# A change to a kernel

A Trainium2 kernel in raw Bass for eight cores. Each change is traced through the code before it is run; then its result is given, and at the end why.

## The reference

~~~python
import numpy as np
import jax
import jax.numpy as jnp
def _softmax(x, axis=-1):
    return jax.nn.softmax(x, axis=axis)
def _gelu(x):
    return jax.nn.gelu(x, approximate=True)
def _silu(x):
    return jax.nn.silu(x)
def _sigmoid(x):
    return jax.nn.sigmoid(x)
def _layernorm(x, axis=-1, eps=1e-5):
    m = jnp.mean(x, axis=axis, keepdims=True)
    v = jnp.var(x, axis=axis, keepdims=True)
    return (x - m) / jnp.sqrt(v + eps)
def _scatter_add(tgt, idx, src, axis=0):
    return tgt.at[idx].add(src)
def _segment_sum(src, seg, n):
    return jax.ops.segment_sum(src, seg, n)
kernel_name = 'mk_seq_preln_d1_jaxref_2048_3bf881'
def setup_inputs(seed: int = 0):
    np.random.seed(seed)
    _w = jnp.asarray
    def _L0_attn_setup():
        import jax, jax.numpy as jnp
        import numpy as np
        HIDDEN = 2048
        NUM_HEADS = 16
        HEAD_DIM = HIDDEN // NUM_HEADS
        RANK = 64
        BATCH = 1
        SEQ = 2048
        key = jax.random.key(seed)
        k1, k2, k3, k4, k5 = jax.random.split(key, 5)
        s_in = 0.02
        return {'hidden_states': jax.random.normal(k1, (BATCH, SEQ, HIDDEN), jnp.float32), 'Wq': jax.random.normal(k2, (RANK, HIDDEN), jnp.float32) * s_in, 'Wk': jax.random.normal(k3, (RANK, HIDDEN), jnp.float32) * s_in, 'Wv': jax.random.normal(k4, (HIDDEN, HIDDEN), jnp.float32) * s_in, 'Wo': jax.random.normal(k5, (HIDDEN, HIDDEN), jnp.float32) * s_in}
    _L0_attn_in = _L0_attn_setup()
    def _L0_ffn_setup():
        import jax, jax.numpy as jnp
        import numpy as np
        B, S, D, H = (4, 2048, 2048, 8192)
        def fwht(x):
            orig_shape = x.shape
            n = orig_shape[-1]
            x = x.reshape(-1, n)
            h = 1
            while h < n:
                xb = x.reshape(-1, n // (2 * h), 2, h)
                a = xb[:, :, 0, :]
                b = xb[:, :, 1, :]
                x = jnp.stack([a + b, a - b], axis=2).reshape(-1, n)
                h *= 2
            scale = jnp.asarray(1.0 / np.sqrt(n), dtype=x.dtype)
            return (x * scale).reshape(orig_shape)
        key = jax.random.key(seed)
        kx, k1, k2, k3 = jax.random.split(key, 4)
        x = jax.random.normal(kx, (B, S, D), dtype=jnp.float32)
        W1 = jax.random.normal(k1, (H, D), dtype=jnp.float32) * (1.0 / np.sqrt(D))
        W2 = jax.random.normal(k2, (D, H), dtype=jnp.float32) * (1.0 / np.sqrt(H))
        W3 = jax.random.normal(k3, (H, D), dtype=jnp.float32) * (1.0 / np.sqrt(D))
        return {'x': x, 'W1': W1, 'W2': W2, 'W3': W3}
    _L0_ffn_in = _L0_ffn_setup()
    _d = {
        "L0_attn_hidden_states": _L0_attn_in["hidden_states"],
        "L0_attn_Wq": _L0_attn_in["Wq"],
        "L0_attn_Wk": _L0_attn_in["Wk"],
        "L0_attn_Wv": _L0_attn_in["Wv"],
        "L0_attn_Wo": _L0_attn_in["Wo"],
        "L0_ffn_W1": _L0_ffn_in["W1"],
        "L0_ffn_W2": _L0_ffn_in["W2"],
        "L0_ffn_W3": _L0_ffn_in["W3"],
    }
    _x0 = _d["L0_attn_hidden_states"]
    _d["L0_attn_hidden_states"] = jax.random.normal(jax.random.fold_in(jax.random.key(seed), 1), (2, 4096, 2048), dtype=_x0.dtype)
    del _x0
    return _d
def reference(L0_attn_hidden_states, L0_attn_Wq, L0_attn_Wk, L0_attn_Wv, L0_attn_Wo, L0_ffn_W1, L0_ffn_W2, L0_ffn_W3):
    def _L0_attn_ref(hidden_states, Wq, Wk, Wv, Wo):
        import jax, jax.numpy as jnp
        import numpy as np
        HIDDEN = 2048
        NUM_HEADS = 16
        HEAD_DIM = HIDDEN // NUM_HEADS
        RANK = 64
        BATCH = 1
        SEQ = 2048
        b, s, _ = hidden_states.shape
        qf = hidden_states @ Wq.T
        kf = hidden_states @ Wk.T
        head_f = jnp.ones((NUM_HEADS, RANK), hidden_states.dtype)
        scores = jnp.einsum('hr,bir,bjr->bhij', head_f, qf, kf)
        attn = jax.nn.softmax(scores.astype(jnp.float32), axis=-1).astype(hidden_states.dtype)
        v = (hidden_states @ Wv.T).reshape(b, s, NUM_HEADS, HEAD_DIM).transpose(0, 2, 1, 3)
        out = jnp.einsum('bhij,bhjd->bhid', attn, v)
        out = out.transpose(0, 2, 1, 3).reshape(b, s, HIDDEN)
        return out @ Wo.T
    def _L0_ffn_ref(x, W1, W2, W3):
        import jax, jax.numpy as jnp
        import numpy as np
        B, S, D, H = (4, 2048, 2048, 8192)
        def fwht(x):
            orig_shape = x.shape
            n = orig_shape[-1]
            x = x.reshape(-1, n)
            h = 1
            while h < n:
                xb = x.reshape(-1, n // (2 * h), 2, h)
                a = xb[:, :, 0, :]
                b = xb[:, :, 1, :]
                x = jnp.stack([a + b, a - b], axis=2).reshape(-1, n)
                h *= 2
            scale = jnp.asarray(1.0 / np.sqrt(n), dtype=x.dtype)
            return (x * scale).reshape(orig_shape)
        up_gate = jnp.einsum('bsd,hd->bsh', x, W1)
        up_lin = jnp.einsum('bsd,hd->bsh', x, W3)
        hidden = jax.nn.silu(up_gate) * up_lin
        hidden = fwht(hidden)
        out = jnp.einsum('bsh,dh->bsd', hidden, W2)
        return out
    x = L0_attn_hidden_states
    x = x + _L0_attn_ref(_layernorm(x, axis=-1), L0_attn_Wq, L0_attn_Wk, L0_attn_Wv, L0_attn_Wo)
    x = x + _L0_ffn_ref(_layernorm(x, axis=-1), L0_ffn_W1, L0_ffn_W2, L0_ffn_W3)
    return x
~~~

## The kernel

This version passes the check below.

~~~python
import numpy as np
import ml_dtypes
import concourse.bass as bass
import concourse.mybir as mybir
from concourse.bass_utils import run_bass_kernel_spmd
from contextlib import ExitStack
F32 = mybir.dt.float32
BF16 = mybir.dt.bfloat16
U8 = mybir.dt.uint8
AF = mybir.ActivationFunctionType
ALU = mybir.AluOpType
AX = mybir.AxisListType.X
D = 2048
S = 4096
HD = 8192
NJ = S // 128
NG = NJ // 4
OWN = 1024
NI = OWN // 128
NA = HD // 128
EPS = 1e-5
FWHT_SCALE = 1.0 / float(np.sqrt(HD))
KB = 1024
UNITS = [(0, 0), (1, 0), (0, 1), (1, 1)] + [(a, tt) for a in range(2, NA) for tt in range(2)]
UNIT_OF = {at: u for u, at in enumerate(UNITS)}
def build_program():
    nc = bass.Bass("TRN2", target_bir_lowering=False)
    xT = nc.dram_tensor("xT", [NJ, 128, D], F32, kind="ExternalInput").ap()
    wqkH = nc.dram_tensor("wqkH", [128, 16 * 128], F32, kind="ExternalInput").ap()
    wvH = nc.dram_tensor("wvH", [16, 128, 16 * 128], F32, kind="ExternalInput").ap()
    woH = nc.dram_tensor("woH", [4, 128, 4 * D], F32, kind="ExternalInput").ap()
    w1H = nc.dram_tensor("w1H", [NA, 128, 16 * 128], F32, kind="ExternalInput").ap()
    w3H = nc.dram_tensor("w3H", [NA, 128, 16 * 128], F32, kind="ExternalInput").ap()
    w2H = nc.dram_tensor("w2H", [64, 128, 4 * 512], F32, kind="ExternalInput").ap()
    h128_in = nc.dram_tensor("h128", [128, 128], BF16, kind="ExternalInput").ap()
    h64p_in = nc.dram_tensor("h64p", [128, 128], BF16, kind="ExternalInput").ap()
    idt_in = nc.dram_tensor("idt", [128, 128], BF16, kind="ExternalInput").ap()
    out = nc.dram_tensor("out", [OWN, D], F32, kind="ExternalOutput").ap()
    x2_dram = nc.dram_tensor("x2_scratch", [OWN, D], F32, kind="Internal").ap()
    es = ExitStack()
    with es:
        def sb(name, shape, dtype):
            return es.enter_context(nc.sbuf_tensor(name, shape, dtype))
        def sem(name):
            return es.enter_context(nc.semaphore(name))
        def sems(name, n):
            return [sem(f"{name}{i}") for i in range(n)]
        idt = sb("idt_t", [128, 128], BF16)
        h128 = sb("h128_t", [128, 128], BF16)
        h64p = sb("h64p_t", [128, 128], BF16)
        onesf = sb("onesf", [128, 1], F32)
        eps_t = sb("eps_t", [128, 1], F32)
        bn = [sb(f"bn{i}", [128, 4, 6], F32) for i in range(2)]
        mv = sb("mv", [128, NJ, 2], F32)
        lnv = sb("lnv", [128, NJ], F32)
        rstd = sb("rstd", [128, NJ], F32)
        nmr = sb("nmr", [128, NJ], F32)
        mx = sb("mx", [128, 8, NG], F32)
        m_col = sb("m_col", [128, 8], F32)
        m_bf = sb("m_bf", [128, 8], BF16)
        linv = sb("linv", [128, 8], F32)
        pacc = sb("pacc", [128, 512], F32)
        ar = sb("arena", [128, 202 * KB], U8)
        R0, R1, R2, R3 = 0, 128 * KB, 160 * KB, 192 * KB
        def carve(off, dtype, *shape):
            nb = int(np.prod(shape)) * mybir.dt.size(dtype)
            ap = ar[:, off:off + nb].bitcast(dtype)
            if len(shape) == 2:
                ap = ap.rearrange("p (c t) -> p c t", c=shape[0], t=shape[1])
            if len(shape) == 3:
                ap = ap.rearrange("p (b c t) -> p b c t", b=shape[0], c=shape[1], t=shape[2])
            return ap
        y_tok = carve(R0, BF16, 4, NJ, 512)
        wo_sb = carve(R0, BF16, 16, D)
        u_sb = carve(R0 + 64 * KB, BF16, 16, OWN)
        y2n = [carve(R0 + (96 + 4 * i) * KB, BF16, 16, 128) for i in range(2)]
        xb = [carve(R0 + (104 + 8 * i) * KB, F32, 4, 512) for i in range(3)]
        hp = carve(R0, BF16, 64, OWN)
        pt = carve(R1, BF16, NJ, 512)
        wqk = carve(R1, BF16, 16, 128)
        y2 = carve(R1, BF16, 16, OWN)
        yT = [carve(R2 + 16 * KB * i, BF16, 16, 512) for i in range(2)]
        z_sb = carve(R2, BF16, 16, OWN)
        w1_sb = [carve(R2 + 8 * KB * i, BF16, 16, 128) for i in range(4)]
        w3_sb = [carve(R2 + 8 * KB * i + 4 * KB, BF16, 16, 128) for i in range(4)]
        w2_sb = [carve(R2 + 4 * KB * i if i < 8 else R1 + 4 * KB * (i - 8), BF16, 4, 512)
                 for i in range(16)]
        kf = carve(R3, BF16, S)
        qf = carve(R3 + 8 * KB, BF16, OWN)
        wv_sb = [carve(R3, BF16, 16, 128), carve(R3 + 4 * KB, BF16, 16, 128),
                 carve(R0 + 96 * KB, BF16, 16, 128), carve(R0 + 100 * KB, BF16, 16, 128)]
        sg = [carve(R3 + KB * i, BF16, 512) for i in range(4)]
        h1s = [carve(R3 + 4 * KB + 2 * KB * i, BF16, OWN) for i in range(2)]
        x3 = [carve(R3 + 2 * KB * i, F32, 512) for i in range(4)]
        pair = [es.enter_context(nc.psum_tensor(f"pp{i}", [128, 1024], F32)) for i in range(4)]
        bank = [pair[i // 2][:, (i % 2) * 512:(i % 2 + 1) * 512] for i in range(8)]
        bank_t = [b.bitcast(BF16).rearrange("p (c t) -> p c t", c=8, t=128) for b in bank]
        bank_bf = [b.bitcast(BF16) for b in bank]
        s_cst = sem("s_cst")
        s_idt = sem("s_idt")
        s_wqk = sem("s_wqk")
        s_x = sems("s_xld", NJ)
        s_bn = sem("s_bn")
        s_mv = sem("s_mv")
        s_rs = sem("s_rs")
        s_nmr = sem("s_nmr")
        s_nmD = sem("s_nmD")
        s_nmA = sem("s_nmA")
        s_T = sem("s_T")
        s_Te = sem("s_Te")
        s_K = sem("s_K")
        s_kf = sem("s_kf")
        s_S = sem("s_S")
        s_rm = sem("s_rm")
        s_mb = sem("s_mb")
        s_tr = sem("s_tr")
        s_aug = sem("s_aug")
        s_ST = sem("s_ST")
        s_exp = sem("s_exp")
        s_ay = sem("s_ay")
        s_z = sem("s_z")
        s_lred = sem("s_lred")
        s_l = sem("s_l")
        s_linv = sem("s_linv")
        s_wv = sems("s_wv", 4)
        s_v = sem("s_v")
        s_u = sem("s_u")
        s_wo = sems("s_wo", 4)
        s_wom = sem("s_wom")
        s_xb = sems("s_xb", 3)
        s_x2 = sem("s_x2")
        s_bn2 = sem("s_bn2")
        s_mv2 = sem("s_mv2")
        s_rs2 = sem("s_rs2")
        s_y2n = sem("s_y2n")
        s_xst = sems("s_xst", 3)
        s_T2 = sem("s_T2")
        s_y2e = sem("s_y2e")
        s_w1 = sems("s_w1_", 4)
        s_w3 = sems("s_w3_", 4)
        s_g = sem("s_g")
        s_lm = sem("s_lm")
        s_silu = sem("s_silu")
        s_hid = sem("s_hid")
        s_h = sem("s_h")
        s_h1e = sem("s_h1e")
        s_sc = sems("s_sc", 2)
        s_h64 = sem("s_h64")
        s_h2e = sem("s_h2e")
        s_w2 = sems("s_w2_", 16)
        s_w2m = sem("s_w2m")
        s_dn = sem("s_dn")
        s_x2l = sems("s_x2l", 4)
        s_x3 = sem("s_x3")
        s_out = sems("s_out", 4)
        N_CST = 3
        def kf_count(g):
            return g + 1 + min(g + 1, 2)
        def pool_program(e):
            def load_x(jc):
                e.dma_start(out=y_tok[:, :, jc, :],
                            in_=xT[jc, :, :].rearrange("p (b t) -> p b t", b=4, t=512)).then_inc(s_x[jc], 16)
            for jc in range(4):
                load_x(jc)
            e.dma_start(out=wqk.rearrange("p c q -> p (c q)"), in_=wqkH[:, :]).then_inc(s_wqk, 16)
            for jc in range(4, NJ):
                load_x(jc)
            def load_wv(i):
                e.dma_start(out=wv_sb[i % 4].rearrange("p c q -> p (c q)"),
                            in_=wvH[i, :, :]).then_inc(s_wv[i % 4], 16)
            def load_wo(q):
                e.dma_start(out=wo_sb[:, 4 * q:4 * q + 4, :].rearrange("p c o -> p (c o)"),
                            in_=woH[q, :, :]).then_inc(s_wo[q], 16)
            e.wait_ge(s_ST, 32)
            load_wv(0)
            load_wv(1)
            e.wait_ge(s_ay, 20)
            load_wo(0)
            load_wo(1)
            e.wait_ge(s_ay, 24)
            load_wo(2)
            load_wo(3)
            e.wait_ge(s_ay, 32)
            load_wv(2)
            load_wv(3)
            for i in range(4, 16):
                e.wait_ge(s_v, i - 3)
                load_wv(i)
            for a in range(NA):
                if a == 0:
                    e.wait_ge(s_v, 16)
                if a >= 4:
                    e.wait_ge(s_g, UNIT_OF[a - 4, 1] + 1)
                e.dma_start(out=w1_sb[a % 4].rearrange("p c q -> p (c q)"),
                            in_=w1H[a, :, :]).then_inc(s_w1[a % 4], 16)
                if a >= 4:
                    e.wait_ge(s_lm, UNIT_OF[a - 4, 1] + 1)
                e.dma_start(out=w3_sb[a % 4].rearrange("p c q -> p (c q)"),
                            in_=w3H[a, :, :]).then_inc(s_w3[a % 4], 16)
            for q in range(64):
                if q < 8:
                    if q % 2 == 0:
                        e.wait_ge(s_g, UNIT_OF[60 + q // 2, 1] + 1)
                    else:
                        e.wait_ge(s_lm, UNIT_OF[60 + q // 2, 1] + 1)
                elif q < 16:
                    e.wait_ge(s_lm, 128)
                else:
                    ob, bq = divmod(q, 16)
                    e.wait_ge(s_w2m, (2 * ob - 1) * 16 + bq + 1)
                e.dma_start(out=w2_sb[q % 16].rearrange("p c o -> p (c o)"),
                            in_=w2H[q, :, :]).then_inc(s_w2[q % 16], 16)
        def sp_program(e):
            e.dma_start(out=idt[:, :], in_=idt_in[:, :]).then_inc(s_idt, 16)
            e.dma_start(out=h128[:, :], in_=h128_in[:, :]).then_inc(s_idt, 16)
            e.dma_start(out=h64p[:, :], in_=h64p_in[:, :]).then_inc(s_idt, 16)
            def load_xb(ic):
                e.dma_start(out=xb[ic % 3].rearrange("p b t -> p (b t)"),
                            in_=xT[ic, :, :]).then_inc(s_xb[ic % 3], 16)
            e.wait_ge(s_ay, 32)
            for ic in range(3):
                load_xb(ic)
            for ic in range(NI):
                e.wait_ge(s_x2, 4 * ic + 4)
                e.dma_start(out=x2_dram[ic * 128:(ic + 1) * 128, :],
                            in_=xb[ic % 3].rearrange("p b t -> p (b t)")).then_inc(s_xst[ic % 3], 16)
                if ic + 3 < NI:
                    e.wait_ge(s_xst[ic % 3], 16 * (ic // 3 + 1))
                    e.wait_ge(s_y2n, ic + 1)
                    load_xb(ic + 3)
            e.wait_ge(s_xst[0], 48)
            e.wait_ge(s_xst[1], 48)
            e.wait_ge(s_xst[2], 32)
            e.wait_ge(s_wom, 32)
            e.wait_ge(s_y2n, NI)
            e.wait_ge(s_T2, 2 * NI)
            for a in range(NA):
                e.wait_ge(s_h1e, UNIT_OF[a, 1] + 1)
                for s in range(2):
                    e.dma_start(out=hp[s * 64 + a:s * 64 + a + 1, :, :],
                                in_=h1s[a % 2][s * 64:(s + 1) * 64, :]).then_inc(s_sc[a % 2], 16)
            e.wait_ge(s_sc[0], 32 * 32)
            e.wait_ge(s_sc[1], 32 * 32)
            e.wait_ge(s_h, 128)
            for n in range(32):
                p, tc = divmod(n, 4)
                ob, tg = divmod(p, 2)
                tch = tg * 4 + tc
                if n >= 4:
                    e.wait_ge(s_out[n % 4], 16 * (n // 4))
                e.dma_start(out=x3[n % 4],
                            in_=x2_dram[tch * 128:(tch + 1) * 128,
                                        ob * 512:(ob + 1) * 512]).then_inc(s_x2l[n % 4], 16)
            for k in range(4):
                e.wait_ge(s_out[k], 16 * 8)
        def act_program(e):
            def rs(jc):
                e.wait_ge(s_mv, jc + 1)
                e.activation(lnv[:, jc:jc + 1], mv[:, jc, 1:2], AF.Ln, bias=eps_t[:, :]).then_inc(s_rs, 1)
                e.wait_ge(s_rs, 2 * jc + 1)
                e.activation(rstd[:, jc:jc + 1], lnv[:, jc:jc + 1], AF.Exp, scale=-0.5).then_inc(s_rs, 1)
            def norm_act(jc):
                e.wait_ge(s_nmr, jc // 2 + 1)
                yv = y_tok[:, :, jc, :]
                e.activation(yv, yv, AF.Identity, bias=nmr[:, jc:jc + 1],
                             scale=rstd[:, jc:jc + 1]).then_inc(s_nmA, 1)
            def t_evict(jc):
                g, j4 = divmod(jc, 4)
                if g >= 2 and j4 == 0:
                    e.wait_ge(s_K, g - 1)
                for h in range(2):
                    n = 2 * jc + h
                    e.wait_ge(s_T, n + 1)
                    e.copy(yT[g % 2][:, 8 * h:8 * h + 8, j4 * 128:(j4 + 1) * 128],
                           bank_t[n % 4]).then_inc(s_Te, 1)
            def kf_evict(g):
                e.wait_ge(s_K, g + 1)
                if g < 2:
                    e.copy(qf[0:64, g * 512:(g + 1) * 512], bank[4][0:64, :]).then_inc(s_kf, 1)
                e.copy(kf[0:64, g * 512:(g + 1) * 512], bank[4][64:128, :]).then_inc(s_kf, 1)
            e.wait_ge(s_cst, N_CST)
            for jc in range(NJ):
                rs(jc)
                if jc >= 1 and (jc - 1) % 2 == 1:
                    norm_act(jc - 1)
                if jc >= 2:
                    t_evict(jc - 2)
                if jc % 4 == 2 and jc >= 4:
                    kf_evict(jc // 4 - 1)
            norm_act(NJ - 1)
            t_evict(NJ - 2)
            t_evict(NJ - 1)
            kf_evict(NG - 1)
            for hf in range(2):
                if hf == 1:
                    e.wait_ge(s_ay, 16)
                    e.wait_ge(s_lred, 8)
                for jp in range(16):
                    e.wait_ge(s_ST, 16 * hf + jp + 1)
                    e.activation(pt[:, 2 * jp:2 * jp + 2, :], pair[jp % 2][:, :],
                                 AF.Exp).then_inc(s_exp, 1)
                for dc in range(16):
                    e.wait_ge(s_ay, 16 * hf + dc + 1)
                    b = 4 + dc if dc < 4 else dc % 4
                    e.copy(z_sb[:, dc, hf * 512:(hf + 1) * 512], bank[b]).then_inc(s_z, 1)
            for i in range(16):
                e.wait_ge(s_v, i + 1)
                e.copy(u_sb[:, i, :], pair[i % 4][:, :]).then_inc(s_u, 1)
            def rs2(ic):
                e.wait_ge(s_mv2, ic + 1)
                e.activation(lnv[:, ic:ic + 1], mv[:, ic, 1:2], AF.Ln, bias=eps_t[:, :]).then_inc(s_rs2, 1)
                e.wait_ge(s_rs2, 2 * ic + 1)
                e.activation(rstd[:, ic:ic + 1], lnv[:, ic:ic + 1], AF.Exp, scale=-0.5).then_inc(s_rs2, 1)
            def y2_evict(ic):
                for h in range(2):
                    e.wait_ge(s_T2, 2 * ic + h + 1)
                    e.copy(y2[:, 8 * h:8 * h + 8, ic * 128:(ic + 1) * 128],
                           bank_t[6 + h]).then_inc(s_y2e, 1)
            rs2(0)
            for ic in range(1, NI):
                y2_evict(ic - 1)
                rs2(ic)
            def silu(u):
                e.wait_ge(s_g, u + 1)
                if u >= 4:
                    e.wait_ge(s_h, u - 3)
                e.activation(sg[u % 4], bank[u % 2], AF.Silu).then_inc(s_silu, 1)
            def h1_evict(u):
                a, tt = UNITS[u]
                e.wait_ge(s_h, u + 1)
                if a >= 2 and tt == 0:
                    e.wait_ge(s_sc[a % 2], 32 * (a // 2))
                e.copy(h1s[a % 2][:, tt * 512:(tt + 1) * 512], bank[4 + u % 2]).then_inc(s_h1e, 1)
            silu(0)
            y2_evict(NI - 1)
            for u in range(1, 128):
                silu(u)
                h1_evict(u - 1)
            h1_evict(127)
            for b in range(64):
                e.wait_ge(s_h64, b + 1)
                e.activation(hp[:, b, :], pair[2 + b % 2][:, :], AF.Copy,
                             scale=FWHT_SCALE).then_inc(s_h2e, 1)
            for n in range(32):
                p, tc = divmod(n, 4)
                ob, tg = divmod(p, 2)
                tch = tg * 4 + tc
                e.wait_ge(s_x3, n + 1)
                e.dma_start(out=out[tch * 128:(tch + 1) * 128, ob * 512:(ob + 1) * 512],
                            in_=x3[n % 4]).then_inc(s_out[n % 4], 16)
        def dve_program(e):
            e.memset(onesf[:, :], 1.0).then_inc(s_cst, 1)
            e.memset(eps_t[:, :], EPS).then_inc(s_cst, 1)
            e.memset(kf[64:65, :], 1.0).then_inc(s_cst, 1)
            def stats(jc):
                e.wait_ge(s_x[jc], 16)
                for b in range(4):
                    e.bn_stats(bn[jc % 2][:, b, :], y_tok[:, b, jc, :]).then_inc(s_bn, 1)
                e.wait_ge(s_bn, 4 * jc + 4)
                e.bn_aggr(mv[:, jc, :], bn[jc % 2][:, :, :]).then_inc(s_mv, 1)
            def norm(jc):
                e.wait_ge(s_rs, 2 * jc + 2)
                if jc % 2 == 0:
                    yv = y_tok[:, :, jc, :]
                    e.tensor_scalar(yv, yv, mv[:, jc, 0:1], rstd[:, jc:jc + 1],
                                    ALU.subtract, ALU.mult).then_inc(s_nmD, 1)
                else:
                    e.scalar_tensor_tensor(nmr[:, jc:jc + 1], mv[:, jc, 0:1], -1.0,
                                           rstd[:, jc:jc + 1], ALU.mult, ALU.mult).then_inc(s_nmr, 1)
            def row_max(n, ic, g, b):
                e.wait_ge(s_S, n + 1)
                e.reduce_max(mx[:, ic, g:g + 1], bank[b], axis=AX).then_inc(s_rm, 1)
            def max_row(hf, b):
                e.wait_ge(s_rm, 32 * hf + 32)
                e.reduce_max(m_col[:, 4 * hf:4 * hf + 4], mx[:, 4 * hf:4 * hf + 4, :],
                             axis=AX).then_inc(s_mb, 1)
                e.wait_ge(s_mb, 2 * hf + 1)
                e.tensor_copy(m_bf[:, 4 * hf:4 * hf + 4], m_col[:, 4 * hf:4 * hf + 4]).then_inc(s_mb, 1)
                e.wait_ge(s_tr, hf + 1)
                e.tensor_scalar_mul(qf[64:65, hf * 512:(hf + 1) * 512], bank_bf[b][0:1, 0:512],
                                    -1.0).then_inc(s_aug, 1)
            def l_reduce(hf, k):
                e.wait_ge(s_exp, 16 * hf + 16)
                if hf == 1:
                    e.wait_ge(s_l, 1)
                e.reduce_sum(pacc[:, 64 * k:64 * k + 64],
                             pt[:, :, 64 * k:64 * k + 64].rearrange("p j i -> p i j"),
                             axis=AX).then_inc(s_lred, 1)
            def l_inverse(hf):
                e.wait_ge(s_l, hf + 1)
                e.reciprocal(linv[:, 4 * hf:4 * hf + 4], bank[4][:, 0:4]).then_inc(s_linv, 1)
            for jc in range(NJ):
                stats(jc)
                if jc >= 1:
                    norm(jc - 1)
                if jc % 4 == 3 and jc >= 4:
                    for ic in range(4):
                        n = 4 * (jc // 4 - 1) + ic
                        row_max(n, ic, jc // 4 - 1, 5 + n % 3)
            norm(NJ - 1)
            for ic in range(4):
                n = 4 * (NG - 1) + ic
                row_max(n, ic, NG - 1, 5 + n % 3)
            max_row(0, 4)
            for k in range(8):
                for m in range(4 * k, 4 * k + 4):
                    row_max(32 + m, 4 + m // 8, m % 8, 4 + m % 4)
                l_reduce(0, k)
            max_row(1, 5)
            l_inverse(0)
            for k in range(8):
                l_reduce(1, k)
            l_inverse(1)
            def norm2(ic):
                e.wait_ge(s_rs2, 2 * ic + 2)
                if ic >= 2:
                    e.wait_ge(s_T2, 2 * (ic - 2) + 2)
                e.tensor_scalar(y2n[ic % 2].rearrange("p c t -> p (c t)"),
                                xb[ic % 3].rearrange("p b t -> p (b t)"),
                                mv[:, ic, 0:1], rstd[:, ic:ic + 1],
                                ALU.subtract, ALU.mult).then_inc(s_y2n, 1)
            e.wait_ge(s_v, 16)
            for ic in range(NI):
                e.wait_ge(s_xb[ic % 3], 16 * (ic // 3 + 1))
                for ob in range(4):
                    n = 4 * ic + ob
                    xv = xb[ic % 3][:, ob, :]
                    e.wait_ge(s_wom, n + 1)
                    if n == 0:
                        e.wait_ge(s_linv, 2)
                    e.scalar_tensor_tensor(xv, bank[n % 6], linv[:, ic:ic + 1], xv,
                                           ALU.mult, ALU.add).then_inc(s_x2, 1)
                    if ob == 0 and ic >= 1:
                        norm2(ic - 1)
                    e.wait_ge(s_x2, n + 1)
                    e.bn_stats(bn[ic % 2][:, ob, :], xv).then_inc(s_bn2, 1)
                e.wait_ge(s_bn2, 4 * ic + 4)
                e.bn_aggr(mv[:, ic, :], bn[ic % 2][:, :, :]).then_inc(s_mv2, 1)
            norm2(NI - 1)
            for u in range(128):
                e.wait_ge(s_silu, u + 1)
                e.wait_ge(s_lm, u + 1)
                e.tensor_tensor(sg[u % 4], sg[u % 4], bank[2 + u % 2], ALU.mult).then_inc(s_hid, 1)
            for n in range(32):
                p, tc = divmod(n, 4)
                e.wait_ge(s_dn, n + 1)
                e.wait_ge(s_x2l[n % 4], 16 * (n // 4 + 1))
                e.tensor_tensor(x3[n % 4], x3[n % 4], bank[4 * (p % 2) + tc], ALU.add).then_inc(s_x3, 1)
        def pe_program(e):
            def y_cols(jc, dc):
                return y_tok[:, dc // 4, jc, (dc % 4) * 128:(dc % 4 + 1) * 128]
            def transposes(jc):
                if jc % 2 == 0:
                    e.wait_ge(s_nmD, jc // 2 + 1)
                else:
                    e.wait_ge(s_nmA, jc // 2 + 1)
                for h in range(2):
                    n = 2 * jc + h
                    if n >= 4:
                        e.wait_ge(s_Te, n - 3)
                    for c in range(8):
                        mm = e.transpose(bank_t[n % 4][:, c, :], y_cols(jc, 8 * h + c), idt[:, :])
                    mm.then_inc(s_T, 1)
            def kq(g):
                if g == 0:
                    e.wait_ge(s_wqk, 16)
                else:
                    e.wait_ge(s_kf, kf_count(g - 1))
                e.wait_ge(s_Te, 8 * g + 8)
                for c in range(16):
                    mm = e.matmul(bank[4], wqk[:, c, :], yT[g % 2][:, c, :],
                                  start=(c == 0), stop=(c == 15))
                mm.then_inc(s_K, 1)
            def score(n, ii, j, b):
                e.matmul(bank[b], qf[0:64, ii * 128:(ii + 1) * 128], kf[0:64, j * 512:(j + 1) * 512],
                         start=True, stop=True).then_inc(s_S, 1)
            def scores0(g):
                e.wait_ge(s_kf, kf_count(g))
                for ic in range(4):
                    n = 4 * g + ic
                    if n >= 3:
                        e.wait_ge(s_rm, n - 2)
                    score(n, ic, g, 5 + n % 3)
            def max_transpose(hf, b):
                e.wait_ge(s_mb, 2 * hf + 2)
                for ic in range(4):
                    mm = e.transpose(bank_bf[b][0:1, ic * 128:(ic + 1) * 128],
                                     m_bf[:, 4 * hf + ic:4 * hf + ic + 1], idt[:, :])
                mm.then_inc(s_tr, 1)
            def scores_t(hf, jp):
                if jp >= 2:
                    e.wait_ge(s_exp, 16 * hf + jp - 1)
                for h in range(2):
                    jc = 2 * jp + h
                    mm = e.matmul(bank[2 * (jp % 2) + h], kf[0:65, jc * 128:(jc + 1) * 128],
                                  qf[0:65, hf * 512:(hf + 1) * 512], start=True, stop=True)
                mm.then_inc(s_ST, 1)
            def l_matmul(hf):
                e.wait_ge(s_lred, 8 * hf + 8)
                for ic in range(4):
                    mm = e.matmul(bank[4][:, ic:ic + 1], pacc[:, ic * 128:(ic + 1) * 128], onesf[:, :],
                                  start=True, stop=True)
                mm.then_inc(s_l, 1)
            e.wait_ge(s_idt, 48)
            for jc in range(NJ):
                transposes(jc)
                if jc % 4 == 1 and jc >= 4:
                    kq(jc // 4 - 1)
                if jc % 4 == 2 and jc >= 4:
                    scores0(jc // 4 - 1)
            kq(NG - 1)
            scores0(NG - 1)
            e.wait_ge(s_kf, kf_count(NG - 1))
            max_transpose(0, 4)
            for hf in range(2):
                e.wait_ge(s_aug, hf + 1)
                e.wait_ge(s_rm, 32 * hf + 32)
                if hf == 0:
                    e.wait_ge(s_Te, 64)
                else:
                    e.wait_ge(s_z, 14)
                scores_t(hf, 0)
                if hf == 1:
                    e.wait_ge(s_z, 16)
                    e.wait_ge(s_linv, 1)
                scores_t(hf, 1)
                for jp in range(16):
                    e.wait_ge(s_exp, 16 * hf + jp + 1)
                    for jc in (2 * jp, 2 * jp + 1):
                        for dc in range(4):
                            mm = e.matmul(bank[4 + dc], y_cols(jc, dc), pt[:, jc, :],
                                          start=(jc == 0), stop=(jc == NJ - 1))
                            if jc == NJ - 1:
                                mm.then_inc(s_ay, 1)
                    if jp + 2 < 16:
                        scores_t(hf, jp + 2)
                for dc in range(4, 16):
                    if dc >= 8:
                        e.wait_ge(s_z, 16 * hf + dc - 3)
                    for jc in range(NJ):
                        mm = e.matmul(bank[dc % 4], y_cols(jc, dc), pt[:, jc, :],
                                      start=(jc == 0), stop=(jc == NJ - 1))
                    mm.then_inc(s_ay, 1)
                    if hf == 0 and dc < 12:
                        for m in range(4 * (dc - 4), 4 * (dc - 4) + 4):
                            if m < 4:
                                e.wait_ge(s_z, m + 1)
                            else:
                                e.wait_ge(s_rm, 32 + m - 3)
                            score(32 + m, 4 + m // 8, m % 8, 4 + m % 4)
                    if hf == 0 and dc == 13:
                        e.wait_ge(s_rm, 64)
                        max_transpose(1, 5)
                    if dc == 13:
                        e.wait_ge(s_z, 16 * hf + 4)
                        l_matmul(hf)
            for i in range(16):
                e.wait_ge(s_wv[i % 4], 16 * (i // 4 + 1))
                if i == 2:
                    e.wait_ge(s_linv, 2)
                if i >= 4:
                    e.wait_ge(s_u, i - 3)
                for c in range(16):
                    if i == 0:
                        e.wait_ge(s_z, 16 + max(c + 1, 14))
                    if i == 1 and c == 0:
                        e.wait_ge(s_z, 32)
                    for hf in range(2):
                        mm = e.matmul(bank[2 * (i % 4) + hf], wv_sb[i % 4][:, c, :],
                                      z_sb[:, c, hf * 512:(hf + 1) * 512],
                                      start=(c == 0), stop=(c == 15))
                mm.then_inc(s_v, 1)
            def t2(ic):
                e.wait_ge(s_y2n, ic + 1)
                for h in range(2):
                    if ic >= 1:
                        e.wait_ge(s_y2e, 2 * (ic - 1) + h + 1)
                    for c in range(8):
                        mm = e.transpose(bank_t[6 + h][:, c, :], y2n[ic % 2][:, 8 * h + c, :], idt[:, :])
                    mm.then_inc(s_T2, 1)
            for ic in range(NI):
                for ob in range(4):
                    n = 4 * ic + ob
                    if n >= 6:
                        e.wait_ge(s_x2, n - 5)
                    for c in range(16):
                        if n == 0:
                            if c % 4 == 0:
                                e.wait_ge(s_wo[c // 4], 16)
                            e.wait_ge(s_u, max(c + 1, 13))
                        mm = e.matmul(bank[n % 6], u_sb[:, c, ic * 128:(ic + 1) * 128],
                                      wo_sb[:, c, ob * 512:(ob + 1) * 512],
                                      start=(c == 0), stop=(c == 15))
                    mm.then_inc(s_wom, 1)
                    if ob == 2 and ic >= 1:
                        t2(ic - 1)
            def had128(u):
                e.wait_ge(s_hid, u + 1)
                if u >= 2:
                    e.wait_ge(s_h1e, u - 1)
                e.matmul(bank[4 + u % 2], h128[:, :], sg[u % 4], start=True, stop=True).then_inc(s_h, 1)
            for u in range(128):
                a, tt = UNITS[u]
                e.wait_ge(s_w1[a % 4], 16 * (a // 4 + 1))
                e.wait_ge(s_y2e, 8 * tt + 8)
                if u < 2:
                    e.wait_ge(s_x2, 31 + u)
                else:
                    e.wait_ge(s_silu, u - 1)
                for c in range(16):
                    mm = e.matmul(bank[u % 2], w1_sb[a % 4][:, c, :], y2[:, c, tt * 512:(tt + 1) * 512],
                                  start=(c == 0), stop=(c == 15))
                mm.then_inc(s_g, 1)
                if u >= 1:
                    had128(u - 1)
                e.wait_ge(s_w3[a % 4], 16 * (a // 4 + 1))
                if u >= 2:
                    e.wait_ge(s_hid, u - 1)
                for c in range(16):
                    mm = e.matmul(bank[2 + u % 2], w3_sb[a % 4][:, c, :], y2[:, c, tt * 512:(tt + 1) * 512],
                                  start=(c == 0), stop=(c == 15))
                mm.then_inc(s_lm, 1)
                if u == 0:
                    t2(NI - 1)
            had128(127)
            def had64(b):
                if b >= 2:
                    e.wait_ge(s_h2e, b - 1)
                for h in range(2):
                    mm = e.matmul(bank[4 + 2 * (b % 2) + h], h64p[:, :], hp[:, b, h * 512:(h + 1) * 512],
                                  start=True, stop=True)
                mm.then_inc(s_h64, 1)
            e.wait_ge(s_sc[0], 32 * 32)
            e.wait_ge(s_sc[1], 32 * 32)
            e.wait_ge(s_silu, 128)
            e.wait_ge(s_hid, 128)
            e.wait_ge(s_h1e, 128)
            had64(0)
            had64(1)
            for p in range(8):
                ob, tg = divmod(p, 2)
                for b in range(64):
                    q = 16 * ob + b // 4
                    if b % 4 == 0:
                        e.wait_ge(s_w2[q % 16], 16 * (ob + 1))
                    if p == 0:
                        e.wait_ge(s_h2e, b + 1)
                    if p == 1 and b == 0:
                        e.wait_ge(s_h2e, 64)
                    for tc in range(4):
                        if p >= 2 and b == 0:
                            e.wait_ge(s_x3, 4 * (p - 2) + tc + 1)
                        mm = e.matmul(bank[4 * (p % 2) + tc],
                                      hp[:, b, (4 * tg + tc) * 128:(4 * tg + tc + 1) * 128],
                                      w2_sb[q % 16][:, b % 4, :], start=(b == 0), stop=(b == 63))
                        if b == 63:
                            mm.then_inc(s_dn, 1)
                    if b % 4 == 3 and b != 63:
                        mm.then_inc(s_w2m, 1)
                    if p == 0 and b + 2 < 64:
                        had64(b + 2)
        with nc.Block() as block:
            block.gpsimd(pool_program)
            block.sync(sp_program)
            block.scalar(act_program)
            block.vector(dve_program)
            block.tensor(pe_program)
    return nc
def _hadamard(n):
    h = np.array([[1.0]], dtype=np.float32)
    while h.shape[0] < n:
        h = np.block([[h, h], [h, -h]])
    return h
def prep_inputs(L0_attn_hidden_states, L0_attn_Wq, L0_attn_Wk, L0_attn_Wv,
                L0_attn_Wo, L0_ffn_W1, L0_ffn_W2, L0_ffn_W3):
    x = np.asarray(L0_attn_hidden_states)
    wqkT = np.concatenate([np.asarray(L0_attn_Wq), np.asarray(L0_attn_Wk)], axis=0).T
    wvT = np.asarray(L0_attn_Wv).T
    woT = np.asarray(L0_attn_Wo).T
    w1T = np.asarray(L0_ffn_W1).T
    w3T = np.asarray(L0_ffn_W3).T
    w2T = np.asarray(L0_ffn_W2).T
    base = {
        "wqkH": np.ascontiguousarray(
            wqkT.reshape(16, 128, 128).transpose(1, 0, 2).reshape(128, 16 * 128)),
        "wvH": np.ascontiguousarray(
            wvT.reshape(16, 128, 16, 128).transpose(2, 1, 0, 3).reshape(16, 128, 16 * 128)),
        "woH": np.ascontiguousarray(
            woT.reshape(4, 4, 128, D).transpose(0, 2, 1, 3).reshape(4, 128, 4 * D)),
        "w1H": np.ascontiguousarray(
            w1T.reshape(16, 128, NA, 128).transpose(2, 1, 0, 3).reshape(NA, 128, 16 * 128)),
        "w3H": np.ascontiguousarray(
            w3T.reshape(16, 128, NA, 128).transpose(2, 1, 0, 3).reshape(NA, 128, 16 * 128)),
        "w2H": np.ascontiguousarray(
            w2T.reshape(64, 2, 16, 4, 4, 512).transpose(4, 2, 1, 0, 3, 5).reshape(64, 128, 4 * 512)),
        "idt": np.eye(128, dtype=ml_dtypes.bfloat16),
        "h128": _hadamard(128).astype(ml_dtypes.bfloat16),
    }
    h64 = _hadamard(64)
    h64p = np.zeros((128, 128), dtype=np.float32)
    h64p[0:64, 0:64] = h64
    h64p[64:128, 64:128] = h64
    base["h64p"] = h64p.astype(ml_dtypes.bfloat16)
    in_maps = []
    for core in range(8):
        b, r = core // 4, core % 4
        m = dict(base)
        m["xT"] = np.ascontiguousarray(np.roll(x[b], -r * OWN, axis=0).reshape(NJ, 128, D))
        in_maps.append(m)
    return in_maps
def kernel(**inputs):
    in_maps = prep_inputs(**inputs)
    nc = build_program()
    res = run_bass_kernel_spmd(nc, in_maps, core_ids=list(range(8)))
    out = np.empty((2, S, D), dtype=np.float32)
    for core in range(8):
        b, r = core // 4, core % 4
        out[b, r * OWN:(r + 1) * OWN, :] = res.results[core]["out"]
    return out
~~~

## The check

Each version is built for the chip and then run in the instruction-level simulator with its race detector on. The run must end, and the outputs must be finite and agree with the reference within bounds. A version can fail by a data race, a semaphore race, a deadlock, NaN or inf, wrong values, a read of memory that it has not written, or a refusal by the build. The simulator fills memory that was never written with NaN and refuses most reads of bytes that still belong to an earlier tile.

## Change 1, to the kernel above

~~~diff
--- before.py
+++ after.py
@@ -147,6 +147,7 @@
         s_sc = sems("s_sc", 2)
         s_h64 = sem("s_h64")
         s_h2e = sem("s_h2e")
+        s_h2d = sem("s_h2d")
         s_w2 = sems("s_w2_", 16)
         s_w2m = sem("s_w2m")
         s_dn = sem("s_dn")
@@ -337,10 +338,10 @@
                 silu(u)
                 h1_evict(u - 1)
             h1_evict(127)
-            for b in range(64):
-                e.wait_ge(s_h64, b + 1)
-                e.activation(hp[:, b, :], pair[2 + b % 2][:, :], AF.Copy,
-                             scale=FWHT_SCALE).then_inc(s_h2e, 1)
+            for t in range(64):
+                k, h = divmod(t, 2)
+                e.wait_ge(s_h64, 2 * t + 2)
+                e.copy(hp[:, 2 * k, h * 512:(h + 1) * 512], bank[4 + 2 * (t % 2)]).then_inc(s_h2e, 1)
             for n in range(32):
                 p, tc = divmod(n, 4)
                 ob, tg = divmod(p, 2)
@@ -441,6 +442,11 @@
                 e.wait_ge(s_silu, u + 1)
                 e.wait_ge(s_lm, u + 1)
                 e.tensor_tensor(sg[u % 4], sg[u % 4], bank[2 + u % 2], ALU.mult).then_inc(s_hid, 1)
+            for t in range(64):
+                k, h = divmod(t, 2)
+                e.wait_ge(s_h64, 2 * t + 2)
+                e.tensor_copy(hp[:, 2 * k + 1, h * 512:(h + 1) * 512],
+                              bank[5 + 2 * (t % 2)]).then_inc(s_h2d, 1)
             for n in range(32):
                 p, tc = divmod(n, 4)
                 e.wait_ge(s_dn, n + 1)
@@ -623,13 +629,21 @@
                 if u == 0:
                     t2(NI - 1)
             had128(127)
-            def had64(b):
-                if b >= 2:
-                    e.wait_ge(s_h2e, b - 1)
-                for h in range(2):
-                    mm = e.matmul(bank[4 + 2 * (b % 2) + h], h64p[:, :], hp[:, b, h * 512:(h + 1) * 512],
-                                  start=True, stop=True)
-                mm.then_inc(s_h64, 1)
+            def had64(t):
+                k, h = divmod(t, 2)
+                if t >= 2:
+                    e.wait_ge(s_h2e, t - 1)
+                    e.wait_ge(s_h2d, t - 1)
+                bank_a = bank[4 + 2 * (t % 2)]
+                bank_b = bank[5 + 2 * (t % 2)]
+                cols = slice(h * 512, (h + 1) * 512)
+                lo, hi = slice(0, 64), slice(64, 128)
+                e.matmul(bank_a[lo, :], h64p[lo, 0:64], hp[lo, 2 * k, cols], start=True, stop=True)
+                e.matmul(bank_b[lo, :], h64p[hi, 64:128], hp[hi, 2 * k + 1, cols], start=True, stop=True)
+                e.matmul(bank_a[hi, :], h64p[lo, 0:64], hp[lo, 2 * k + 1, cols],
+                         start=True, stop=True).then_inc(s_h64, 1)
+                e.matmul(bank_b[hi, :], h64p[hi, 64:128], hp[hi, 2 * k, cols],
+                         start=True, stop=True).then_inc(s_h64, 1)
             e.wait_ge(s_sc[0], 32 * 32)
             e.wait_ge(s_sc[1], 32 * 32)
             e.wait_ge(s_silu, 128)
@@ -643,10 +657,13 @@
                     q = 16 * ob + b // 4
                     if b % 4 == 0:
                         e.wait_ge(s_w2[q % 16], 16 * (ob + 1))
-                    if p == 0:
+                    if p == 0 and b % 2 == 0:
                         e.wait_ge(s_h2e, b + 1)
+                    if p == 0 and b % 2 == 1:
+                        e.wait_ge(s_h2d, b)
                     if p == 1 and b == 0:
                         e.wait_ge(s_h2e, 64)
+                        e.wait_ge(s_h2d, 64)
                     for tc in range(4):
                         if p >= 2 and b == 0:
                             e.wait_ge(s_x3, 4 * (p - 2) + tc + 1)
@@ -671,6 +688,15 @@
     while h.shape[0] < n:
         h = np.block([[h, h], [h, -h]])
     return h
+def _down_rows():
+    rows = np.empty((64, 128), dtype=np.int64)
+    a = np.arange(64) * 128
+    for k in range(32):
+        rows[2 * k, 0:64] = a + 2 * k
+        rows[2 * k, 64:128] = a + 2 * k + 1
+        rows[2 * k + 1, 0:64] = a + 64 + 2 * k + 1
+        rows[2 * k + 1, 64:128] = a + 64 + 2 * k
+    return rows
 def prep_inputs(L0_attn_hidden_states, L0_attn_Wq, L0_attn_Wk, L0_attn_Wv,
                 L0_attn_Wo, L0_ffn_W1, L0_ffn_W2, L0_ffn_W3):
     x = np.asarray(L0_attn_hidden_states)
@@ -692,7 +718,7 @@
         "w3H": np.ascontiguousarray(
             w3T.reshape(16, 128, NA, 128).transpose(2, 1, 0, 3).reshape(NA, 128, 16 * 128)),
         "w2H": np.ascontiguousarray(
-            w2T.reshape(64, 2, 16, 4, 4, 512).transpose(4, 2, 1, 0, 3, 5).reshape(64, 128, 4 * 512)),
+            w2T[_down_rows()].reshape(16, 4, 128, 4, 512).transpose(3, 0, 2, 1, 4).reshape(64, 128, 4 * 512)),
         "idt": np.eye(128, dtype=ml_dtypes.bfloat16),
         "h128": _hadamard(128).astype(ml_dtypes.bfloat16),
     }
~~~

### Trace

1. The diff, hunk by hunk.
 - A new semaphore `s_h2d`.
 - ACT: the 64 evictions `hp[:, b, :]` from `pair[2 + b % 2]` with `AF.Copy, scale=FWHT_SCALE` become 64 `e.copy` calls on `hp[:, 2k, h*512..]` from `bank[4 + 2*(t % 2)]`, incrementing `s_h2e`.
 - DVE: 64 new `tensor_copy` calls on `hp[:, 2k+1, ...]` from `bank[5 + 2*(t % 2)]`, incrementing `s_h2d`, placed before the x3 loop.
 - PE: `had64(t)` becomes four 64x64 matmuls, with two increments of `s_h64`.
 - PE: the down loop waits on `s_h2e` for even b, on `s_h2d` for odd b, and on both at p=1.
 - Host: `_down_rows()` permutes the rows of W2 into `w2H`.

2. Semaphore budget. The arrays come to 32+4+4+3+3+4+4+2+16+4+4 = 80, and the single semaphores are about fifty. One more stays below the 256 on the core, of which some are reserved. This closes.

3. `s_h64` counts. Per t, the third and fourth matmuls each increment, so after t the value is 2t+2, and both consumers wait `2 * t + 2`: 2 at t=0, 64 at t=31, 128 at t=63. Can the wait pass before the first two matmuls land? The Trainium skill's TensorE page states that matmuls start and complete in program order, so the fourth completion covers the other three. Every increment comes from one engine, so a count cannot be met by a different set of increments.

4. Array tiles and banks. Matmul 1: rows 0-63, output `bank_a[lo]`. Matmul 2: rows 64-127, output `bank_b[lo]`. Matmul 3: rows 0-63, output `bank_a[hi]`. Matmul 4: rows 64-127, output `bank_b[hi]`. Do two row tiles write one bank? The PSUM page warns against that, but `bank_a` is fed only by row tile 0 and `bank_b` only by row tile 64. Within one bank the two writes cover different quadrants, so the second `start=True` clears no bits of the first. Each lhsT/rhs pair begins on the same partition, 0 or 64, and outputs begin at 0 or 64, which are legal starts. Widths are 512 fp32, one bank.

5. Bank reuse. t=0 uses banks 4 and 5, t=1 banks 6 and 7, t=2 banks 4 and 5 again after `s_h2e >= 1` and `s_h2d >= 1`, meaning both evictions of t=0 are done. At t=63 the value is 62, meaning t=61 is evicted. ACT reads banks 4 and 6, DVE reads 5 and 7: never one bank at once. First use of banks 4 and 5 follows `s_h1e >= 128`; banks 6 and 7 last served `t2`, whose evictions were needed by `s_y2e` waits. At p=1 the down matmuls use banks 4-7 after `s_h2e >= 64` and `s_h2d >= 64`. Closed.

6. In-place `hp`. Does ACT overwrite `hp[:, 2k, cols]` while matmul 4 still reads it? Matmuls 1 and 4 read block 2k, matmuls 2 and 3 block 2k+1, all complete at 2t+2, and both engines wait for that value. Other t touch other columns or blocks. The DMA writes into hp are ahead of the first `had64` through `s_sc`, and every eviction follows a `had64`.

7. Down-loop waits at p=0, where tg=0 reads columns 0-511, thus h=0 and t=2k. For b=2k the wait `s_h2e >= b+1` = 2k+1 covers t=2k. For b=2k+1 the wait `s_h2d >= b` = 2k+1 covers t=2k too. For b=63: `s_h2d >= 63`, t=62. The h=1 halves are read at p=1, behind 64 on both. All suffice.

8. Deadlock. `had64(b+2)` issues after down step b, needing evictions through t=b, whose matmuls were issued two steps earlier. DVE finishes 64 copies before its x3 loop, whose first wait `s_dn >= 1` comes from p=0, b=63; PE at p=1 does not need `s_x3`, and p=2 needs the x3 adds, which follow the copies. No cycle.

9. Index mapping. The scatter puts hidden index a*128+s*64+b at `hp[s*64+a, b]`. `bank_a[lo]` holds s=0, b=2k; `bank_a[hi]` holds s=0, b=2k+1; `bank_b[lo]` holds s=1, b=2k+1; `bank_b[hi]` holds s=1, b=2k. `_down_rows` gives a+2k, a+2k+1, a+64+2k+1, a+64+2k in that order. The reshape (16,4,128,4,512), transposed (3,0,2,1,4), yields (ob, q, p, b%4, column), which is how `w2_sb[q % 16][:, b % 4, :]` is read. The permutation is consistent.

10. Scale. Where does the 1/sqrt(8192) of the reference's `fwht` now enter? Previously only at `scale=FWHT_SCALE` in the removed activation. The new ACT line is `e.copy(hp[...], bank[...])` and the DVE line is `tensor_copy`; neither multiplies. `h64p` is filled from `_hadamard(64)` with entries ±1, and `h128` likewise. `w2H` is a pure gather and reshape. `FWHT_SCALE` stays defined but no remaining line uses it. The final `x3` add takes the PSUM sum unscaled. So the FFN term is about 90.5 times too large on every element, finite in bf16 and fp32 since the exponent range is ample.

11. Weighing. Synchronization, banks, operands and row permutation all close. The missing normalization is certain on every schedule and reaches all outputs: with an FFN term of order one or below, the addition becomes tens of units off. The forecast is a completed run with finite but wrong values.

Verdict before the run: it gives wrong values (chance of passing: 3 in 100).

### Result

The version gave wrong values.

~~~text
output 0 (2, 4096, 2048): relative error 4.875e+01 (under 2e-2 is asked for); farthest at (0, 3716, 121): 678.8909912109375 for 8.92747688293457
~~~

## Trying a fix

Step 10 found it: `FWHT_SCALE` left with the old activation. An excess factor of 90.5 turns 8.927 into 678.891 if that element's FFN term is about 7.49, likely here. Both new evictions must multiply in fp32; folding the scale into bf16 `h64p` would round it.

~~~diff
--- before.py
+++ after.py
@@ -342,5 +342,6 @@
                 k, h = divmod(t, 2)
                 e.wait_ge(s_h64, 2 * t + 2)
-                e.copy(hp[:, 2 * k, h * 512:(h + 1) * 512], bank[4 + 2 * (t % 2)]).then_inc(s_h2e, 1)
+                e.activation(hp[:, 2 * k, h * 512:(h + 1) * 512], bank[4 + 2 * (t % 2)], AF.Copy,
+                             scale=FWHT_SCALE).then_inc(s_h2e, 1)
             for n in range(32):
                 p, tc = divmod(n, 4)
@@ -446,6 +447,6 @@
                 k, h = divmod(t, 2)
                 e.wait_ge(s_h64, 2 * t + 2)
-                e.tensor_copy(hp[:, 2 * k + 1, h * 512:(h + 1) * 512],
-                              bank[5 + 2 * (t % 2)]).then_inc(s_h2d, 1)
+                e.tensor_scalar_mul(hp[:, 2 * k + 1, h * 512:(h + 1) * 512],
+                                    bank[5 + 2 * (t % 2)], FWHT_SCALE).then_inc(s_h2d, 1)
             for n in range(32):
                 p, tc = divmod(n, 4)
~~~

Every element of `hp` passes through exactly one of the two evictions, so each gets the factor once before the down matmuls. Both calls have forms the kernel already uses, and operands, waits and increments stay as they were. The remaining risk is a second value fault hidden under the large error, such as a wrong row in `_down_rows`; the four tile positions recounted against it agree, so a pass is expected. Chance of passing: 96 in 100.

The patched version passed the check.

The run confirms that the two multiplied evictions restore the values, and with them `_down_rows`; it does not test either hunk alone, and the patched version was not run on a chip. The patch cures the fault and gives up nothing of the change. "Both new evictions must multiply" is too strong: scaling W2 in fp32 on the host, where `w2H` is built, would also supply the factor.

## Why change 1 failed

The deciding rule comes from the reference: its `fwht` multiplies by `1.0 / np.sqrt(n)` exactly once, so the kernel must apply that factor once on every path through `hp`. Before the change every element of the second Hadamard product left PSUM through one ScalarE `activation` that carried it. A chip would be harmed equally, since the arithmetic lacks the factor there too.

The trace in hindsight. Step 10 decided it: it looked for the factor in both evictions and in the host matrices `h64p`, `h128` and `w2H`, and named its size. The failing run ended with finite values, as step 11 forecast. Step 11's size estimate, an FFN term "of order one or below" and an error of "tens of units", is too low for the farthest element: that one is about 670 off, which at an excess factor of 90.5 means a term of about 7.49. The pass bears out step 9's mapping, since a wrong row of W2 would still have given wrong values.

Step 8 is loosely worded where it says of `had64(b+2)` "whose matmuls were issued two steps earlier". `had64(b)` is issued after down step b-2, but `had64(0)` and `had64(1)` precede the loop, so this holds only from b = 2; the conclusion that no cycle exists stands.

Step 3's claim that two increments suffice rests on the TensorE page's program-order completion. The patched version keeps the two increments and the waits for `2 * t + 2`, and it passes with the race detector on, which agrees with the claim.

To carry over. When an eviction that carries a scale is rewritten or split between engines, check that each replacement still applies the constant, or that another linear step on the same path, such as a weight matrix, has taken it over; here a constant left defined but unused marked the loss.
